# A change to a kernel

A Trainium2 kernel in raw Bass for eight cores. Each change is traced through the code before it is run; then its result is given, and at the end why.

## The inputs

From the reference program:

~~~python
kernel_name = 'mk_prb_d1_jaxref_1024_f09f45'
~~~

The reference program's inputs, by name, type and shape, before any split over the cores:

~~~text
L0_attn_hidden_states: float32 [4, 4096, 1024]
L0_attn_Wq: float32 [1024, 1024]
L0_attn_bq: float32 [1024]
L0_attn_Wk: float32 [1024, 1024]
L0_attn_bk: float32 [1024]
L0_attn_Wv: float32 [1024, 1024]
L0_attn_bv: float32 [1024]
L0_ffn_w1: float32 [4096, 1024]
L0_ffn_b1: float32 [4096]
L0_ffn_w2: float32 [1024, 4096]
L0_ffn_b2: float32 [1024]
L0_ffn_gamma: float32 [1024]
L0_ffn_beta: float32 [1024]
~~~

## The kernel

This version passes the check below. Parts that the changes do not touch are left out, as marked.

~~~python
import contextlib
import math
import numpy as np
import ml_dtypes
import concourse.bass as bass
import concourse.mybir as mybir
from concourse.bass_utils import run_bass_kernel_spmd
F32 = mybir.dt.float32
BF16 = mybir.dt.bfloat16
F16 = mybir.dt.float16
F8 = mybir.dt.float8e4
AF = mybir.ActivationFunctionType
ALU = mybir.AluOpType
AX = mybir.AxisListType
BFDT = ml_dtypes.bfloat16
B, S, H = 4, 4096, 1024
HALF = S // 2
FF = 4096
NT_K = S // 128
NT_Q = HALF // 128
SCORE_SCALE = 2.0 / math.sqrt(512.0)
EPS = 1e-5
MAGIC = 1536.0
MAGIC32 = 12582912.0
MV = 0
RSD = 64
NMR = 96
RS2 = 128
NM2 = 144
RIN = 160
W2A, W2B = 192, 208
A127 = 224
RQ = 240
C0 = 256
MAGP = 260
EB = 262
QM = 264
LS = 265
RL = 266
TOT = 268
MW = 270
SW = 272
HM, HA = 274, 275
SX2 = 276
SC2 = 278
AMX = 280
SX = 282
TR_SLOTS = ((11, 12, 13, 14), (9, 11, 12, 14), (9, 11, 12, 14), (9, 11, 12, 14),
            (1, 3, 4, 6), (1, 3, 4, 6), (1, 3, 4, 6), ())
STAT_SLOTS = ((4, 5, 6, 7), (0, 1, 2, 3, 7, 9, 11), (0, 4, 6, 8, 10), (0, 2, 4, 6, 10, 12),
              (0, 1, 4, 6), (0, 2), (), ())
NORM_SLOTS = ((8,), (4,), (1, 11), (7,), (2,), (3,), (), ())
ABS_SLOTS = ((), (0, 2, 4, 10, 13, 15), (0, 1, 6, 7, 8, 10), (0, 2, 4, 6, 13, 15), (0, 2), (), (), ())
NA = sum(len(v) for v in ABS_SLOTS)
ABS_STEP = (1, 1, 1, 1, 1, 1, 1, 2)
QUANT_STEP = (1, 1, 0, 1, 1, 1, 1, 2)
def build_nc():
    nc = bass.Bass("TRN2", target_bir_lowering=False, detect_race_conditions=False,
                   dynamic_dma_scratch_size=4096)
    d = {}
    for name, shape, dt in [
            ("x_keys", [S, H], F32),
            ("wk_c", [8, 128, H], F32), ("wq_c", [8, 128, H], F32), ("wv_c", [8, 128, H], F32),
            ("bk_c", [128, 8], F32), ("bq_c", [128, 8], F32),
            ("w1_c", [8, 128, 4096], F32), ("w2_c", [8, 128, 4096], F32),
            ("b1_bc", [128, FF], F32), ("bv_bc", [128, H], F32), ("b2_bc", [128, H], F32),
# ... lines 67 to 69 left out
        d[name] = nc.dram_tensor(name, shape, dt, kind="ExternalInput").ap()
    out_d = nc.dram_tensor("out", [HALF, H], F32, kind="ExternalOutput").ap()
    part_d = nc.dram_tensor("partial", [HALF, H], F32).ap()
    q_d = nc.dram_tensor("q_sp", [NT_Q, 128, H], BF16).ap()
    w1q_d = nc.dram_tensor("w1q_sp", [8, 128, 4096], F8).ap()
    w2q_d = nc.dram_tensor("w2q_sp", [8, 128, 4096], F8).ap()
    def wsrc(k):
        t = d["w1_c"] if k < 32 else d["w2_c"]
        return t[(k % 32) // 4, :, (k % 4) * 1024:(k % 4 + 1) * 1024]
    def wdst(k):
        t = w1q_d if k < 32 else w2q_d
        return t[(k % 32) // 4, :, (k % 4) * 1024:(k % 4 + 1) * 1024]
    with contextlib.ExitStack() as es:
        def sb(stk, name, shape, dt):
            return stk.enter_context(nc.sbuf_tensor(name, shape, dt))
        def sem(name):
            return es.enter_context(nc.semaphore(name))
        big0 = sb(es, "big0", [128, 32768], BF16)
        big1 = sb(es, "big1", [128, 32768], BF16)
        tin = [sb(es, f"tin{i}", [128, H], BF16) for i in range(2)]
        identb = sb(es, "identb", [128, 128], BF16)
        st = sb(es, "st", [128, 284], F32)
        wsum = sb(es, "wsum", [128, 64], F32)
        pb = [es.enter_context(nc.psum_tensor(f"pb{i}", [128, 512], F32)) for i in range(8)]
        def stc(i, n=1):
            return st[:, i:i + n]
        with contextlib.ExitStack() as es_a:
            x = [sb(es_a, f"x{i}", [128, H], F32) for i in range(8)]
            xnT = [sb(es_a, f"xnT{i}", [128, 4096], BF16) for i in range(2)]
            wk = sb(es_a, "wk", [128, 8192], BF16)
            tab = [sb(es_a, f"tab{i}", [128, 512], F32) for i in range(4)]
            qst = sb(es_a, "qst", [128, 4096], BF16)
            bk = sb(es_a, "bk", [128, 8], F32)
            bq = sb(es_a, "bq", [128, 8], F32)
            onea = sb(es_a, "onea", [128, 1], F32)
            oneb = sb(es_a, "oneb", [128, 1], F32)
            bst = [sb(es_a, f"bst{i}", [128, 12], F32) for i in range(2)]
            def stage_k(pi):
                return big0[:, 4096 + pi * 2048:4096 + (pi + 1) * 2048].bitcast(F32)
            def stage_q(pi):
                return big1[:, 8192 + pi * 2048:8192 + (pi + 1) * 2048].bitcast(F32)
            def stage_w(u):
                return big0[:, 20480 + (u % 6) * 2048:20480 + (u % 6 + 1) * 2048].bitcast(F32)
            wq = big1[:, 24576:32768]
            qst_v = qst[:].rearrange("p (t f) -> p t f", t=4)
            def mv(t, n):
                return st[:, MV + 2 * t:MV + 2 * (t + n)].rearrange("p (t s) -> p t s", s=2)
            def mean(t, n):
                return mv(t, n)[:, :, 0]
            def var(t, n):
                return mv(t, n)[:, :, 1]
            PB, TB = pb[0:6], pb[6:8]
            a_c = sem("a_identity_loaded")
            a_b = sem("a_biases_loaded")
            a_x = [sem(f"a_x_loaded{i}") for i in range(8)]
            a_wk = [sem(f"a_wk_loaded{i}") for i in range(8)]
            a_wq = [sem(f"a_wq_loaded{i}") for i in range(8)]
            a_wkc = sem("a_wk_cast")
            a_wqc = sem("a_wq_cast")
            a_tab = [sem(f"a_table_loaded{i}") for i in range(4)]
# ... lines 130 to 132 left out
            a_nmr = sem("a_nmr_made")
            a_xn = sem("a_xn_made")
            a_xnv = sem("a_xn_made_dve")
            a_trx = sem("a_xn_transposed")
# ... lines 137 to 139 left out
            a_one = sem("a_one_set")
            a_mm = sem("a_bank_done")
            a_ev = sem("a_bank_evicted")
            a_qsp = [sem(f"a_q_spilled{i}") for i in range(4)]
            a_f2 = sem("a_ffn_norm_step")
            a_r2 = sem("a_ffn_norm_scale_made")
            a_ws = [sem(f"a_w_piece_loaded{i}") for i in range(6)]
            a_ab = sem("a_w_piece_summed")
            a_tin = [sem(f"a_tile_loaded{i}") for i in range(2)]
            def banks(g):
                return 16 if g < 4 else 8
            def bank0(g):
                return 16 * g if g < 4 else 64 + 8 * (g - 4)
            def stat_tile(g, s):
                return 4 + sum(len(v) for v in STAT_SLOTS[:g]) + STAT_SLOTS[g].index(s) if s in STAT_SLOTS[g] else None
            def norm_batch(g, s):
                return 1 + sum(len(v) for v in NORM_SLOTS[:g]) + NORM_SLOTS[g].index(s) if s in NORM_SLOTS[g] else None
            def abs_piece(g, s):
                return sum(len(v) for v in ABS_SLOTS[:g]) + ABS_SLOTS[g].index(s) if s in ABS_SLOTS[g] else None
            def applied(t):
                return t + 1 if t < 4 else t
            with nc.Block("phaseA") as blk:
                @blk.sync
                def _(e):
                    def load_x(t):
                        if t == 11:
                            e.wait_ge(a_xnv, 1)
                        elif 8 <= t:
                            e.wait_ge(a_xn, applied(t - 8))
                        e.dma_start(out=x[t % 8][:], in_=d["x_keys"][t * 128:(t + 1) * 128, :]).then_inc(a_x[t % 8], 16)
                    def load_tab(g, b):
                        if g:
                            e.wait_ge(a_ev, bank0(g) - 8 + 2 * b + 2)
                        e.dma_start(out=tab[b][:], in_=d["rope_c"][4 * g + b]).then_inc(a_tab[b], 16)
                    def load_wk(pi):
                        e.dma_start(out=stage_k(pi), in_=d["wk_c"][pi]).then_inc(a_wk[pi], 16)
                    def load_wq(pi):
                        e.dma_start(out=stage_q(pi), in_=d["wq_c"][pi]).then_inc(a_wq[pi], 16)
                    load_x(0)
                    load_x(1)
                    e.dma_start(out=identb[:], in_=d["ident_b"]).then_inc(a_c, 16)
                    load_x(2)
                    load_x(3)
                    load_wk(0)
                    load_wk(1)
                    e.dma_start(out=bk[:], in_=d["bk_c"]).then_inc(a_b, 16)
                    load_tab(0, 0)
                    load_wk(2)
                    load_wk(3)
                    load_tab(0, 1)
                    load_wk(4)
                    load_wk(5)
                    load_tab(0, 2)
                    load_wk(6)
                    load_wk(7)
                    load_tab(0, 3)
                    e.dma_start(out=bq[:], in_=d["bq_c"]).then_inc(a_b, 16)
                    load_x(4)
                    load_wq(0)
                    load_x(5)
                    load_wq(1)
                    load_x(6)
                    load_wq(2)
                    load_x(7)
                    for pi in range(3, 8):
                        load_wq(pi)
                    for t in range(8, 12):
                        load_x(t)
                    for g in range(7):
                        if 1 <= g <= 2:
                            for j in range(4):
                                load_x(12 + 4 * g + j)
                        for b in range(4):
                            if g == 0:
                                load_x(12 + b)
                            load_tab(g + 1, b)
                            if 2 <= g <= 3:
                                load_x(16 + 4 * g + b)
                @blk.gpsimd
                def _(e):
                    e.memset(onea[:], 1.0).then_inc(a_one, 1)
                    e.wait_ge(a_nmr, 2)
                    for pi in range(8):
                        e.wait_ge(a_wk[pi], 16)
                        e.tensor_copy(wk[:, pi * 1024:(pi + 1) * 1024], stage_k(pi)).then_inc(a_wkc, 1)
                    for pi in range(8):
                        e.wait_ge(a_wq[pi], 16)
                        e.tensor_copy(wq[:, pi * 1024:(pi + 1) * 1024], stage_q(pi)).then_inc(a_wqc, 1)
                    def load_piece(u):
                        if u >= 6:
                            e.wait_ge(a_ab, u - 5)
                        e.dma_start(out=stage_w(u), in_=wsrc(u)).then_inc(a_ws[u % 6], 16)
                    for g in range(5):
                        for s in range(banks(g)):
                            u = abs_piece(g, s)
                            if u is not None and u + 6 < NA:
                                load_piece(u + 6)
                            if g < 4 and s >= 9 and s % 2 == 1:
                                b = (s - 9) // 2
                                e.wait_ge(a_ev, 16 * g + s + 1)
                                e.dma_start(out=q_d[4 * g:4 * g + 4, :, b * 256:(b + 1) * 256].rearrange("t p f -> p t f"),
                                            in_=qst_v[:, :, b * 256:(b + 1) * 256]).then_inc(a_qsp[b], 16)
                        if g == 0:
                            for u in range(6):
                                load_piece(u)
                    for b in range(4):
                        e.wait_ge(a_qsp[b], 16 * 4)
                    for i in range(2):
                        e.dma_start(out=tin[i][:], in_=q_d[i]).then_inc(a_tin[i], 16)
                    e.wait_ge(a_tin[0], 16)
                    e.wait_ge(a_tin[1], 16)
                @blk.tensor
                def _(e):
                    def product(g, s):
                        k = bank0(g) + s
                        pi, own = s % 8, s >= 8
                        bank = PB[k % 6]
                        if k >= 6:
                            e.wait_ge(a_ev, k - 5)
                        if g == 0:
                            e.wait_ge(a_wqc if own else a_wkc, pi + 1)
                        if s == 0:
                            e.wait_ge(a_xnT, 4 * g + 3)
                            if g == 0:
                                e.wait_ge(a_xnTv, 1)
                        w = wq if own else wk
                        for dj in range(8):
                            mm = e.matmul(bank[:], w[:, pi * 1024 + dj * 128:pi * 1024 + (dj + 1) * 128],
                                          xnT[g % 2][:, dj * 512:(dj + 1) * 512], start=(dj == 0), stop=(dj == 7))
                        mm.then_inc(a_mm, 1)
                    def xn_transposes(t):
                        if t == 3:
                            e.wait_ge(a_xnv, 1)
                        else:
                            e.wait_ge(a_xn, applied(t))
                        if t == 4:
                            e.wait_ge(a_xnTv, 1)
                        elif t >= 2:
                            e.wait_ge(a_xnT, t - 1 - (t > 4))
                        dst = TB[t % 2].bitcast(BF16)
                        for j in range(8):
                            tr = e.transpose(dst[:, j * 128:(j + 1) * 128],
                                             big1[:, t * 1024 + j * 128:t * 1024 + (j + 1) * 128], identb[:])
                        tr.then_inc(a_trx, 1)
                    e.wait_ge(a_c, 16)
                    for t in range(4):
                        xn_transposes(t)
                    for g in range(8):
                        for s in range(banks(g)):
                            product(g, s)
                            if s in TR_SLOTS[g]:
                                xn_transposes(4 * g + 4 + TR_SLOTS[g].index(s))
                @blk.vector
                def _(e):
                    nb = 0
                    nf = 0
                    def evict(g, s):
                        k = bank0(g) + s
                        pi, own = s % 8, s >= 8
                        if not own and pi % 2 == 0:
                            e.wait_ge(a_tab[pi // 2], 16 * (g + 1))
                        if g == 1 and s == 0:
                            e.wait_ge(a_wkc, 8)
                        if g == 5 and s == 0:
                            e.wait_ge(a_ab, NA)
                        if own and g and pi % 2 == 0:
                            e.wait_ge(a_qsp[pi // 2], 16 * g)
                        e.wait_ge(a_mm, k + 1)
                        dst = qst_v[:, :, pi * 128:(pi + 1) * 128] if own else big0[:, g * 4096 + pi * 512:g * 4096 + (pi + 1) * 512]
                        e.scalar_tensor_tensor(out=dst, in0=PB[k % 6][:], scalar=(bq if own else bk)[:, pi:pi + 1],
                                               in1=tab[pi // 2][:], op0=ALU.add, op1=ALU.mult).then_inc(a_ev, 1)
                    def row_stats(t):
                        nonlocal nb
                        e.wait_ge(a_x[t % 8], 16 * (t // 8 + 1))
                        for i in range(2):
                            e.bn_stats(bst[t % 2][:, 6 * i:6 * i + 6], x[t % 8][:, 512 * i:512 * i + 512]).then_inc(a_bn, 1)
# ... lines 316 to 318 left out
                    def norm_rin(t, n):
                        nonlocal nb
                        e.wait_ge(a_bn, nb)
                        e.tensor_scalar(out=stc(C0, n), in0=var(t, n), scalar1=EPS, scalar2=None,
                                        op0=ALU.add).then_inc(a_bn, 1)
                        e.wait_ge(a_bn, nb + 1)
                        e.reciprocal(stc(RIN + t, n), stc(C0, n)).then_inc(a_rin, 1)
                        nb += 1
                    def norm_bias(t, n, step):
                        e.wait_ge(a_rsd, step)
                        e.scalar_tensor_tensor(out=stc(NMR + t, n), in0=stc(RSD + t, n), scalar=-1.0, in1=mean(t, n),
                                               op0=ALU.mult, op1=ALU.mult).then_inc(a_nmr, 1)
# ... lines 331 to 339 left out
                    def ffn_bias():
                        e.wait_ge(a_r2, 1)
                        e.scalar_tensor_tensor(out=stc(NM2, 16), in0=stc(RS2, 16), scalar=-1.0, in1=mean(0, 16),
                                               op0=ALU.mult, op1=ALU.mult).then_inc(a_f2, 1)
# ... lines 344 to 346 left out
                    row_stats(2)
                    norm_bias(0, 2, 1)
                    row_stats(3)
                    norm_rin(2, 2)
                    norm_bias(2, 2, 2)
                    e.wait_ge(a_nmr, 2)
                    e.tensor_scalar(out=big1[:, 3 * 1024:4 * 1024], in0=x[3][:], scalar1=stc(RSD + 3),
                                    scalar2=stc(NMR + 3), op0=ALU.mult, op1=ALU.add).then_inc(a_xnv, 1)
                    e.wait_ge(a_trx, 3)
                    e.tensor_copy(xnT[0][:].rearrange("p (j f) -> p j f", j=8)[:, :, 256:384],
                                  TB[0].bitcast(BF16)[:].rearrange("p (j f) -> p j f", j=8)).then_inc(a_xnTv, 1)
                    e.wait_ge(a_b, 32)
                    for g in range(8):
                        for s in range(banks(g)):
                            evict(g, s)
                            t = stat_tile(g, s)
                            if t is not None:
                                row_stats(t)
                            b = norm_batch(g, s)
                            if b is not None:
                                norm_rin(4 * b, 4)
                            b = norm_batch(g, s - 1) if s else None
                            if b is not None:
                                norm_bias(4 * b, 4, b + 2)
                            if g == 6 and s == 1:
                                ffn_norm()
                            if g == 6 and s == 4:
                                ffn_bias()
                @blk.scalar
                def _(e):
                    def norm_sqrt(t, n, step):
                        e.wait_ge(a_rin, step)
                        e.activation(out=stc(RSD + t, n), in_=stc(RIN + t, n), func=AF.Sqrt).then_inc(a_rsd, 1)
                    def apply(t, step):
                        e.wait_ge(a_nmr, step)
                        if t == 8:
                            e.wait_ge(a_wqc, 8)
                        if t == 24:
                            e.wait_ge(a_mm, 64)
                        e.activation(out=big1[:, t * 1024:(t + 1) * 1024], in_=x[t % 8][:], func=AF.Identity,
                                     scale=stc(RSD + t), bias=stc(NMR + t)).then_inc(a_xn, 1)
                    def xnT_evict(t):
                        g = t // 4
                        e.wait_ge(a_trx, t + 1)
                        if g >= 2 and t % 4 == 0:
                            e.wait_ge(a_mm, bank0(g - 1))
                        e.copy(xnT[g % 2][:].rearrange("p (j f) -> p j f", j=8)[:, :, (t % 4) * 128:(t % 4 + 1) * 128],
                               TB[t % 2].bitcast(BF16)[:].rearrange("p (j f) -> p j f", j=8)).then_inc(a_xnT, 1)
                    e.wait_ge(a_one, 1)
                    e.activation(out=oneb[:], in_=onea[:], func=AF.Sqrt).then_inc(a_wrm, 1)
                    norm_sqrt(0, 2, 1)
                    apply(0, 1)
                    apply(1, 1)
                    norm_sqrt(2, 2, 2)
                    xnT_evict(0)
                    apply(2, 2)
                    xnT_evict(1)
                    xnT_evict(3)
                    for g in range(8):
                        for s in range(banks(g)):
                            b = norm_batch(g, s)
                            if b is not None:
                                norm_sqrt(4 * b, 4, b + 2)
                            for j in range(4):
                                b = norm_batch(g, s - 1 - j) if s - 1 - j >= 0 else None
                                if b is not None:
                                    apply(4 * b + j, b + 2)
                            if s in TR_SLOTS[g]:
                                xnT_evict(4 * g + 4 + TR_SLOTS[g].index(s))
                            u = abs_piece(g, s)
                            if u is not None:
                                e.wait_ge(a_ws[u % 6], 16 * (u // 6 + 1))
                                e.activation(out=stage_w(u), in_=stage_w(u), func=AF.Abs,
                                             accum_out=wsum[:, u:u + 1]).then_inc(a_ab, 1)
                            if g == 6 and s == 2:
                                e.wait_ge(a_f2, 4)
                                e.activation(out=stc(RS2, 16), in_=stc(W2B, 16), func=AF.Sqrt).then_inc(a_r2, 1)
        with contextlib.ExitStack() as es_b:
            wv = sb(es_b, "wv", [128, 8192], BF16)
            fb = sb(es_b, "fb", [128, 4096], F32)
            pr = sb(es_b, "pr", [128, 4096], BF16)
            pt = sb(es_b, "pt", [128, 4096], BF16)
            ob = sb(es_b, "ob", [128, H], BF16)
            obT = sb(es_b, "obT", [128, H], BF16)
            xr = [sb(es_b, f"xr{i}", [128, H], F32) for i in range(2)]
            bb = sb(es_b, "bb", [128, H], F32)
            stg = sb(es_b, "stg", [128, 5120], F32)
            onesf = sb(es_b, "onesf", [128, 128], F32)
            mx8 = sb(es_b, "mx8", [128, 8], F32)
            lp = [sb(es_b, f"lp{i}", [128, 8], F32) for i in range(2)]
            prh = pr.bitcast(F16)
            wst = [stg[:, i * 1024:(i + 1) * 1024] for i in range(4)]
# ... lines 439 to 445 left out
            b1s = [big0[:, c * 4096 + 2048:c * 4096 + 3072].bitcast(F32) for c in range(8)]
            w2s = [big1[:, c * 4096:c * 4096 + 2048].bitcast(F8) for c in range(8)]
            FB, OB = pb[0:4], [pb[4:6], pb[6:8]]
            p_bb = sem("p_bias_loaded")
            p_bbs = sem("p_bias_summed")
            p_one = sem("p_ones_set")
            p_in = [sem(f"p_tile_loaded{i}") for i in range(2)]
            p_x = [sem(f"p_residual_loaded{i}") for i in range(2)]
            p_xa = sem("p_residual_biased")
            p_st = [sem(f"p_residual_stored{i}") for i in range(2)]
            p_ws = [sem(f"p_stage_loaded{i}") for i in range(4)]
            p_wvc = sem("p_wv_cast")
            p_abA = sem("p_abs_summed_act")
            p_abV = sem("p_abs_summed_dve")
            p_tot = sem("p_total_made")
            p_bc = sem("p_total_broadcast")
            p_mw = sem("p_scales_made")
            p_q1 = sem("p_w_rounded")
            p_q2 = sem("p_w_clipped")
            p_wq = sem("p_w_quantized")
            p_sp = [sem(f"p_w_spilled{i}") for i in range(2)]
            p_w1 = [sem(f"p_w1_loaded{i}") for i in range(8)]
            p_w2 = [sem(f"p_w2_loaded{i}") for i in range(8)]
# ... lines 469 to 489 left out
            p_mag = sem("p_magic_set")
            p_gb = sem("p_gamma_beta_loaded")
            p_l2 = [sem(f"p_ffn_row_loaded{i}") for i in range(2)]
            p_ln = sem("p_ffn_row_normed")
            p_gm = sem("p_ffn_row_scaled")
            p_bt = sem("p_ffn_row_shifted")
            p_am = sem("p_ffn_row_max_step")
            p_rs = sem("p_ffn_row_scale_made")
            p_qx = sem("p_ffn_row_rounded")
            p_cx = sem("p_ffn_row_centred")
            def abs_chunks(i, c):
                if not 1 <= i <= 5:
                    return []
                k0 = NA + 9 * (i - 1) + sum(ABS_STEP[:c])
                return [k for k in range(k0, k0 + ABS_STEP[c]) if k < 64]
            def quant_chunks(i, c):
                if not 6 <= i <= 13:
                    return []
                k0 = 8 * (i - 6) + sum(QUANT_STEP[:c])
                return list(range(k0, k0 + QUANT_STEP[c]))
            with nc.Block("pipeline") as blk:
                @blk.sync
                def _(e):
                    def transpose(t, c):
                        if t < 16:
                            e.wait_ge(p_ex, 8 * t + c + 1)
                        else:
                            e.wait_ge(p_ce, 8 * (t - 16) + c + 1)
                        if t:
                            e.wait_ge(p_pv, 8 * (t - 1) + c + 1)
                        e.dma_start_transpose(
                            out=pt[:, c * 512:(c + 1) * 512].rearrange("p (s q) -> p s q", s=4),
                            in_=pr[:, c * 512:(c + 1) * 512]).then_inc(p_tr[c], 16)
                    def load_x(t):
                        e.dma_start(out=xr[t % 2][:], in_=d["x_keys"][t * 128:(t + 1) * 128, :]).then_inc(p_x[t % 2], 16)
                    e.dma_start(out=bb[:], in_=d["bv_bc"]).then_inc(p_bb, 16)
                    e.dma_start(out=xr[0][:], in_=d["b2_bc"]).then_inc(p_bb, 16)
                    load_x(1)
                    for i in range(32):
                        if i + 2 < 16:
                            t = i + 2
                            e.wait_ge(p_f, 8 * i + 8)
                            e.dma_start(out=tin[t % 2][:], in_=q_d[t]).then_inc(p_in[t % 2], 16)
                        for c in range(8):
                            transpose(i, c)
                        if i == 0:
                            e.wait_ge(p_bbs, 1)
                            load_x(0)
                        if 2 <= i < 16:
                            e.wait_ge(p_st[i % 2], 16 * (i // 2))
                            load_x(i)
                        if i >= 16:
                            j = i - 16
                            e.wait_ge(p_st[j % 2], 16 * (8 + j // 2))
                            e.dma_start(out=xr[j % 2][:], in_=part_d[j * 128:(j + 1) * 128, :]).then_inc(p_x[j % 2], 16)
                        if 16 <= i + 2 < 32:
                            t = i + 2
                            e.wait_ge(p_f, 8 * i + 8)
                            e.wait_ge(p_cx, t - 15)
                            for h in range(2):
                                e.dma_start_transpose(
                                    out=tin[t % 2][:, h * 512:(h + 1) * 512].rearrange("p (s q) -> p s q", s=4),
                                    in_=xqb[t % 2][:, h * 512:(h + 1) * 512]).then_inc(p_in[t % 2], 16)
                        if i >= 17:
                            j = i - 17
                            e.wait_ge(p_od, 2 * j + 2)
                            e.dma_start(out=out_d[j * 128:(j + 1) * 128, :], in_=xr[j % 2][:]).then_inc(p_st[j % 2], 16)
                        if 1 <= i <= 16:
                            t = i - 1
                            e.wait_ge(p_wev, 2 * t + 2)
                            e.dma_start(out=part_d[t * 128:(t + 1) * 128, :], in_=xr[t % 2][:]).then_inc(p_st[t % 2], 16)
                    for h in range(2):
                        e.wait_ge(p_od, 31 + h)
                        e.dma_start(out=out_d[15 * 128:16 * 128, h * 512:(h + 1) * 512],
                                    in_=xr[1][:, h * 512:(h + 1) * 512]).then_inc(p_st[1], 16)
                    e.wait_ge(p_st[0], 16 * 16)
                    e.wait_ge(p_st[1], 16 * 17)
                @blk.gpsimd
                def _(e):
                    def stage(u):
                        src = d["wv_c"][u] if u < 8 else wsrc(NA + u - 8) if u < 72 - NA else wsrc(u - 72 + NA)
                        e.dma_start(out=wst[u % 4], in_=src).then_inc(p_ws[u % 4], 16)
                    for u in range(4):
                        stage(u)
                    e.memset(stc(MAGP), MAGIC).then_inc(p_mag, 1)
                    e.memset(onesf[:], 1.0).then_inc(p_one, 1)
                    for u in range(8):
                        e.wait_ge(p_ws[u % 4], 16 * (u // 4 + 1))
                        e.tensor_copy(wv[:, u * 1024:(u + 1) * 1024], wst[u % 4]).then_inc(p_wvc, 1)
                        e.wait_ge(p_wvc, u + 1)
                        stage(u + 4)
                    for k in range(NA, 64):
                        if k % 2:
                            e.wait_ge(p_abV, (k - NA) // 2 + 1)
                        else:
                            e.wait_ge(p_abA, (k - NA) // 2 + 1)
                        stage(8 + k - NA + 4)
                    def load_row(f):
                        e.dma_start(out=l2[f % 2], in_=d["x_keys"][f * 128:(f + 1) * 128, :]).then_inc(p_l2[f % 2], 16)
                    for k in range(64):
                        e.wait_ge(p_q2, k + 1)
                        if k < 60:
                            stage(72 - NA + k + 4)
                        if k == 60:
                            e.dma_start(out=gamma, in_=d["gamma_bc"]).then_inc(p_gb, 16)
                        if k == 61:
                            e.dma_start(out=beta, in_=d["beta_bc"]).then_inc(p_gb, 16)
                        if k >= 62:
                            load_row(k - 62)
                        e.wait_ge(p_wq, k + 1)
                        e.dma_start(out=wdst(k), in_=wof[k % 2]).then_inc(p_sp[k % 2], 16)
                    def load_w1(c):
                        e.wait_ge(p_f, 8 * 15 + c + 1)
                        e.dma_start(out=w1s[c], in_=w1q_d[c]).then_inc(p_w1[c], 16)
                        e.dma_start(out=b1s[c], in_=d["b1_bc"][:, c * 512:(c + 1) * 512]).then_inc(p_w1[c], 16)
                    def load_w2(c):
                        e.wait_ge(p_pv, 8 * 15 + c + 1)
                        e.dma_start(out=w2s[c], in_=w2q_d[c]).then_inc(p_w2[c], 16)
                    e.wait_ge(p_gb, 32)
                    e.wait_ge(p_sp[0], 16 * 32)
                    e.wait_ge(p_sp[1], 16 * 32)
                    for c in range(4):
                        load_w1(c)
                    for f in range(16):
                        e.wait_ge(p_ln, f + 1)
                        e.tensor_tensor(out=l2[f % 2], in0=l2[f % 2], in1=gamma, op=ALU.mult).then_inc(p_gm, 1)
                        e.wait_ge(p_gm, f + 1)
                        e.tensor_tensor(out=l2[f % 2], in0=l2[f % 2], in1=beta, op=ALU.add).then_inc(p_bt, 1)
                        if f + 2 < 16:
                            e.wait_ge(p_qx, f + 1)
                            load_row(f + 2)
                        if f == 1:
                            for c in range(4, 8):
                                load_w1(c)
                            load_w2(0)
                        if f == 2:
                            for c in range(1, 8):
                                load_w2(c)
                @blk.tensor
                def _(e):
                    def front(t, c):
                        k = 8 * t + c
                        if k >= 4:
                            e.wait_ge(p_fev, k - 3)
                        if c == 0 and 2 <= t < 16:
                            e.wait_ge(p_in[t % 2], 16 * (t // 2))
                        if c == 0 and t >= 16:
                            e.wait_ge(p_in[t % 2], 112 + 32 * (t // 2 - 7))
                        if t == 16:
                            e.wait_ge(p_w1[c], 32)
                        for j in range(8):
                            mm = e.matmul(FB[k % 4][:], tin[t % 2][:, j * 128:(j + 1) * 128],
                                          (big0[:, c * 4096 + j * 512:c * 4096 + (j + 1) * 512] if t < 16
                                           else w1s[c][:, j * 512:(j + 1) * 512]),
                                          start=(j == 0), stop=(j == 7))
                        mm.then_inc(p_f, 1)
# ... lines 646 to 673 left out
                        dst = OB[t % 2][1].bitcast(BF16)
                        for j in range(8):
                            tr = e.transpose(dst[:, j * 128:(j + 1) * 128], ob[:, j * 128:(j + 1) * 128], identb[:])
                        tr.then_inc(p_otr, 1)
                    def out_product(t, h):
                        e.wait_ge(p_ot, t + 1)
                        if t == 0:
                            e.wait_ge(p_wvc, 8)
                        for j in range(8):
                            mm = e.matmul(OB[t % 2][h][:], obT[:, j * 128:(j + 1) * 128],
                                          wv[:, j * 1024 + h * 512:j * 1024 + (h + 1) * 512],
                                          start=(j == 0), stop=(j == 7))
                        mm.then_inc(p_wvm, 1)
                    for i in range(-1, 32):
# ... lines 688 to 712 left out
                def _(e):
# ... lines 714 to 717 left out
                    def row_scale(t):
# ... lines 719 to 728 left out
                        if f >= 2:
                            e.wait_ge(p_qx, f - 1)
                        e.reciprocal(stc(SX + f % 2), stc(A127 + f)).then_inc(p_rs, 1)
                        e.tensor_scalar(out=stc(RQ + f), in0=stc(A127 + f), scalar1=stc(MW), scalar2=None,
                                        op0=ALU.mult).then_inc(p_am, 1)
                        na += 3
                    def row_centre(t):
                        f = t - 16
                        e.wait_ge(p_qx, f + 1)
                        e.tensor_scalar(out=xqb[f % 2], in0=xqf[f % 2], scalar1=-MAGIC, scalar2=None,
                                        op0=ALU.add).then_inc(p_cx, 1)
# ... lines 740 to 790 left out
                    def centre(t, c):
                        e.wait_ge(p_qz, 8 * (t - 16) + c + 1)
                        e.tensor_scalar(out=pr[:, c * 512:(c + 1) * 512], in0=prh[:, c * 512:(c + 1) * 512],
                                        scalar1=-MAGIC, scalar2=None, op0=ALU.add).then_inc(p_ce, 1)
                    def softmax_sum(t):
                        nonlocal nl
                        e.wait_ge(p_ex, 8 * t + 8)
                        e.reduce_sum(stc(LS), lp[t % 2][:], axis=AX.X).then_inc(p_l, 1)
                        e.wait_ge(p_l, nl + 1)
                        e.reciprocal(stc(RL + t % 2), stc(LS)).then_inc(p_l, 1)
                        nl += 2
                    def abs_sum(k):
                        u = 8 + k - NA
                        e.wait_ge(p_ws[u % 4], 16 * (u // 4 + 1))
                        e.reduce_sum(wsum[:, k:k + 1], wst[u % 4], axis=AX.X, apply_absolute_value=True).then_inc(p_abV, 1)
                    def quantize(k):
                        u = 72 - NA + k
                        e.wait_ge(p_ws[u % 4], 16 * (u // 4 + 1))
                        e.tensor_scalar(out=wst[u % 4], in0=wst[u % 4], scalar1=stc(SW + (k >= 32)), scalar2=MAGIC32,
                                        op0=ALU.mult, op1=ALU.add).then_inc(p_q1, 1)
                        e.wait_ge(p_q1, k + 1)
                        if k:
                            e.wait_ge(p_wq, k)
                        e.tensor_scalar(out=wob, in0=wst[u % 4], scalar1=-MAGIC32, scalar2=-1.0,
                                        op0=ALU.add, op1=ALU.max).then_inc(p_q2, 1)
                        e.wait_ge(p_q2, k + 1)
                        if k >= 2:
                            e.wait_ge(p_sp[k % 2], 16 * (k // 2))
                        e.tensor_scalar(out=wof[k % 2], in0=wob, scalar1=1.0, scalar2=None,
                                        op0=ALU.min, saturate=False).then_inc(p_wq, 1)
# ... lines 821 to 825 left out
                    for i in range(-1, 32):
# ... lines 827 to 829 left out
                        for c in range(8):
# ... lines 831 to 862 left out
                            if c == 0:
                                if i == 6:
                                    e.wait_ge(p_abA, 32 - NA // 2)
                                    e.wait_ge(p_abV, 32 - NA // 2)
                                    e.reduce_sum(stc(TOT, 2), wsum[:].rearrange("p (a k) -> p a k", a=2),
                                                 axis=AX.X).then_inc(p_tot, 1)
# ... lines 869 to 917 left out
                def _(e):
# ... lines 919 to 927 left out
                    def out_evict(t):
# ... lines 929 to 932 left out
                        for h in range(2):
                            e.activation(out=ob[:, h * 512:(h + 1) * 512], in_=OB[t % 2][h][:], func=AF.Identity,
                                         scale=stc(RL + t % 2)).then_inc(p_oa, 1)
                    def quant(t, c):
                        e.wait_ge(p_sx, t - 15)
                        e.wait_ge(p_tr[c], 16 * t)
                        e.activation(out=prh[:, c * 512:(c + 1) * 512], in_=fb[:, c * 512:(c + 1) * 512], func=AF.Identity,
                                     scale=stc(SX2 + t % 2), bias=stc(MAGP)).then_inc(p_qz, 1)
                    def gelu(t, c):
                        e.wait_ge(p_fev, 8 * t + c + 1)
                        e.activation(out=fb[:, c * 512:(c + 1) * 512], in_=fb[:, c * 512:(c + 1) * 512],
                                     func=AF.Gelu).then_inc(p_ge, 1)
                    def abs_sum(k):
                        u = 8 + k - NA
                        e.wait_ge(p_ws[u % 4], 16 * (u // 4 + 1))
                        if k > NA:
                            e.wait_ge(p_abA, (k - NA) // 2)
                        e.activation(out=wob, in_=wst[u % 4], func=AF.Abs,
                                     accum_out=wsum[:, k:k + 1]).then_inc(p_abA, 1)
                    def row_norm(t):
                        f = t - 16
                        e.wait_ge(p_l2[f % 2], 16 * (f // 2 + 1))
                        e.activation(out=l2[f % 2], in_=l2[f % 2], func=AF.Identity, scale=stc(RS2 + f),
                                     bias=stc(NM2 + f)).then_inc(p_ln, 1)
                    def row_round(t):
# ... lines 958 to 962 left out
                        if f == 1:
                            e.wait_ge(p_sp[0], 16 * 32)
                            e.wait_ge(p_sp[1], 16 * 32)
                        if f >= 2:
                            e.wait_ge(p_in[f % 2], 112 + 32 * (f // 2))
                        e.activation(out=xqf[f % 2], in_=l2[f % 2], func=AF.Identity, scale=stc(SX + f % 2),
                                     bias=stc(MAGP)).then_inc(p_qx, 1)
                    e.activation(out=lp[1][:, 0:1], in_=stc(MV), func=AF.Exp, scale=0.0).then_inc(p_wrm, 1)
                    for i in range(32):
                        if i < 16:
# ... lines 973 to 1007 left out
_NC_CACHE = []
def kernel(**inputs):
    X = np.ascontiguousarray(np.asarray(inputs["L0_attn_hidden_states"],
# ... lines 1011 to 1014 left out
    bq = np.asarray(inputs["L0_attn_bq"], dtype=np.float32)
    bk = np.asarray(inputs["L0_attn_bk"], dtype=np.float32)
# ... lines 1017 to 1025 left out
    def feature_chunks(w):
        return np.ascontiguousarray(w.T[:, perm].reshape(8, 128, 8, 128).transpose(2, 1, 0, 3).reshape(8, 128, H))
# ... lines 1028 to 1050 left out
        order = np.roll(np.arange(S), -hh * HALF)
        tabs = sincos[order].reshape(8, 512, 4, 128).transpose(0, 2, 3, 1).reshape(32, 128, 512)
        in_maps.append(dict(shared, x_keys=np.ascontiguousarray(X[b][order]), rope_c=np.ascontiguousarray(tabs)))
# ... lines 1054 to 1063 left out
~~~

## The check

Each version is built for the chip and then run in the instruction-level simulator with its race detector on. The run must end, and the outputs must be finite and agree with the reference within bounds. A version can fail by a data race, a semaphore race, a deadlock, NaN or inf, wrong values, a read of memory that it has not written, or a refusal by the build. The simulator fills memory that was never written with NaN and refuses most reads of bytes that still belong to an earlier tile.

## Change 1, to the kernel above

~~~diff
--- before.py
+++ after.py
@@ -50,7 +50,7 @@
 STAT_SLOTS = ((4, 5, 6, 7), (0, 1, 2, 3, 7, 9, 11), (0, 4, 6, 8, 10), (0, 2, 4, 6, 10, 12),
               (0, 1, 4, 6), (0, 2), (), ())
 NORM_SLOTS = ((8,), (4,), (1, 11), (7,), (2,), (3,), (), ())
-ABS_SLOTS = ((), (0, 2, 4, 10, 13, 15), (0, 1, 6, 7, 8, 10), (0, 2, 4, 6, 13, 15), (0, 2), (), (), ())
+ABS_SLOTS = ((), (), (0, 1, 6, 7, 8, 10), (0, 2, 4, 6, 13, 15), (0, 2), (), (), ())
 NA = sum(len(v) for v in ABS_SLOTS)
 ABS_STEP = (1, 1, 1, 1, 1, 1, 1, 2)
 QUANT_STEP = (1, 1, 0, 1, 1, 1, 1, 2)
@@ -90,11 +90,13 @@
         identb = sb(es, "identb", [128, 128], BF16)
         st = sb(es, "st", [128, 284], F32)
         wsum = sb(es, "wsum", [128, 64], F32)
+        wv = sb(es, "wv", [128, 8192], BF16)
         pb = [es.enter_context(nc.psum_tensor(f"pb{i}", [128, 512], F32)) for i in range(8)]
         def stc(i, n=1):
             return st[:, i:i + n]
         with contextlib.ExitStack() as es_a:
-            x = [sb(es_a, f"x{i}", [128, H], F32) for i in range(8)]
+            x = [wv[:, i * 2048:(i + 1) * 2048].bitcast(F32) for i in range(4)]
+            x += [sb(es_a, f"x{i}", [128, H], F32)[:] for i in range(4, 8)]
             xnT = [sb(es_a, f"xnT{i}", [128, 4096], BF16) for i in range(2)]
             wk = sb(es_a, "wk", [128, 8192], BF16)
             tab = [sb(es_a, f"tab{i}", [128, 512], F32) for i in range(4)]
@@ -120,7 +122,8 @@
                 return mv(t, n)[:, :, 1]
             PB, TB = pb[0:6], pb[6:8]
             a_c = sem("a_identity_loaded")
-            a_b = sem("a_biases_loaded")
+            a_bk = sem("a_key_bias_loaded")
+            a_bq = sem("a_query_bias_loaded")
             a_x = [sem(f"a_x_loaded{i}") for i in range(8)]
             a_wk = [sem(f"a_wk_loaded{i}") for i in range(8)]
             a_wq = [sem(f"a_wq_loaded{i}") for i in range(8)]
@@ -143,6 +146,7 @@
             a_qsp = [sem(f"a_q_spilled{i}") for i in range(4)]
             a_f2 = sem("a_ffn_norm_step")
             a_r2 = sem("a_ffn_norm_scale_made")
+            a_wv = sem("a_wv_loaded")
             a_ws = [sem(f"a_w_piece_loaded{i}") for i in range(6)]
             a_ab = sem("a_w_piece_summed")
             a_tin = [sem(f"a_tile_loaded{i}") for i in range(2)]
@@ -166,7 +170,7 @@
                             e.wait_ge(a_xnv, 1)
                         elif 8 <= t:
                             e.wait_ge(a_xn, applied(t - 8))
-                        e.dma_start(out=x[t % 8][:], in_=d["x_keys"][t * 128:(t + 1) * 128, :]).then_inc(a_x[t % 8], 16)
+                        e.dma_start(out=x[t % 8], in_=d["x_keys"][t * 128:(t + 1) * 128, :]).then_inc(a_x[t % 8], 16)
                     def load_tab(g, b):
                         if g:
                             e.wait_ge(a_ev, bank0(g) - 8 + 2 * b + 2)
@@ -182,7 +186,8 @@
                     load_x(3)
                     load_wk(0)
                     load_wk(1)
-                    e.dma_start(out=bk[:], in_=d["bk_c"]).then_inc(a_b, 16)
+                    e.dma_start(out=bk[:], in_=d["bk_c"]).then_inc(a_bk, 16)
+                    e.dma_start(out=bq[:], in_=d["bq_c"]).then_inc(a_bq, 16)
                     load_tab(0, 0)
                     load_wk(2)
                     load_wk(3)
@@ -193,7 +198,6 @@
                     load_wk(6)
                     load_wk(7)
                     load_tab(0, 3)
-                    e.dma_start(out=bq[:], in_=d["bq_c"]).then_inc(a_b, 16)
                     load_x(4)
                     load_wq(0)
                     load_x(5)
@@ -239,15 +243,20 @@
                                 e.wait_ge(a_ev, 16 * g + s + 1)
                                 e.dma_start(out=q_d[4 * g:4 * g + 4, :, b * 256:(b + 1) * 256].rearrange("t p f -> p t f"),
                                             in_=qst_v[:, :, b * 256:(b + 1) * 256]).then_inc(a_qsp[b], 16)
-                        if g == 0:
-                            for u in range(6):
-                                load_piece(u)
+                                if g == 1 and b < 3:
+                                    load_piece(2 * b)
+                                    load_piece(2 * b + 1)
+                    for j in range(4):
+                        e.wait_ge(a_xn, applied(24 + j))
+                        for u in range(2 * j, 2 * j + 2):
+                            e.dma_start(out=wv[:, u * 1024:(u + 1) * 1024], in_=d["wv_c"][u]).then_inc(a_wv, 16)
                     for b in range(4):
                         e.wait_ge(a_qsp[b], 16 * 4)
                     for i in range(2):
                         e.dma_start(out=tin[i][:], in_=q_d[i]).then_inc(a_tin[i], 16)
                     e.wait_ge(a_tin[0], 16)
                     e.wait_ge(a_tin[1], 16)
+                    e.wait_ge(a_wv, 16 * 8)
                 @blk.tensor
                 def _(e):
                     def product(g, s):
@@ -350,12 +359,13 @@
                     norm_rin(2, 2)
                     norm_bias(2, 2, 2)
                     e.wait_ge(a_nmr, 2)
-                    e.tensor_scalar(out=big1[:, 3 * 1024:4 * 1024], in0=x[3][:], scalar1=stc(RSD + 3),
+                    e.tensor_scalar(out=big1[:, 3 * 1024:4 * 1024], in0=x[3], scalar1=stc(RSD + 3),
                                     scalar2=stc(NMR + 3), op0=ALU.mult, op1=ALU.add).then_inc(a_xnv, 1)
                     e.wait_ge(a_trx, 3)
                     e.tensor_copy(xnT[0][:].rearrange("p (j f) -> p j f", j=8)[:, :, 256:384],
                                   TB[0].bitcast(BF16)[:].rearrange("p (j f) -> p j f", j=8)).then_inc(a_xnTv, 1)
-                    e.wait_ge(a_b, 32)
+                    e.wait_ge(a_bk, 16)
+                    e.wait_ge(a_bq, 16)
                     for g in range(8):
                         for s in range(banks(g)):
                             evict(g, s)
@@ -383,7 +393,7 @@
                             e.wait_ge(a_wqc, 8)
                         if t == 24:
                             e.wait_ge(a_mm, 64)
-                        e.activation(out=big1[:, t * 1024:(t + 1) * 1024], in_=x[t % 8][:], func=AF.Identity,
+                        e.activation(out=big1[:, t * 1024:(t + 1) * 1024], in_=x[t % 8], func=AF.Identity,
                                      scale=stc(RSD + t), bias=stc(NMR + t)).then_inc(a_xn, 1)
                     def xnT_evict(t):
                         g = t // 4
@@ -422,7 +432,6 @@
                                 e.wait_ge(a_f2, 4)
                                 e.activation(out=stc(RS2, 16), in_=stc(W2B, 16), func=AF.Sqrt).then_inc(a_r2, 1)
         with contextlib.ExitStack() as es_b:
-            wv = sb(es_b, "wv", [128, 8192], BF16)
             fb = sb(es_b, "fb", [128, 4096], F32)
             pr = sb(es_b, "pr", [128, 4096], BF16)
             pt = sb(es_b, "pt", [128, 4096], BF16)
@@ -454,7 +463,6 @@
             p_xa = sem("p_residual_biased")
             p_st = [sem(f"p_residual_stored{i}") for i in range(2)]
             p_ws = [sem(f"p_stage_loaded{i}") for i in range(4)]
-            p_wvc = sem("p_wv_cast")
             p_abA = sem("p_abs_summed_act")
             p_abV = sem("p_abs_summed_dve")
             p_tot = sem("p_total_made")
@@ -498,9 +506,9 @@
             p_qx = sem("p_ffn_row_rounded")
             p_cx = sem("p_ffn_row_centred")
             def abs_chunks(i, c):
-                if not 1 <= i <= 5:
+                if not 0 <= i <= 5:
                     return []
-                k0 = NA + 9 * (i - 1) + sum(ABS_STEP[:c])
+                k0 = NA + 9 * i + sum(ABS_STEP[:c])
                 return [k for k in range(k0, k0 + ABS_STEP[c]) if k < 64]
             def quant_chunks(i, c):
                 if not 6 <= i <= 13:
@@ -567,29 +575,24 @@
                 @blk.gpsimd
                 def _(e):
                     def stage(u):
-                        src = d["wv_c"][u] if u < 8 else wsrc(NA + u - 8) if u < 72 - NA else wsrc(u - 72 + NA)
+                        src = wsrc(NA + u) if u < 64 - NA else wsrc(u - 64 + NA)
                         e.dma_start(out=wst[u % 4], in_=src).then_inc(p_ws[u % 4], 16)
                     for u in range(4):
                         stage(u)
                     e.memset(stc(MAGP), MAGIC).then_inc(p_mag, 1)
                     e.memset(onesf[:], 1.0).then_inc(p_one, 1)
-                    for u in range(8):
-                        e.wait_ge(p_ws[u % 4], 16 * (u // 4 + 1))
-                        e.tensor_copy(wv[:, u * 1024:(u + 1) * 1024], wst[u % 4]).then_inc(p_wvc, 1)
-                        e.wait_ge(p_wvc, u + 1)
-                        stage(u + 4)
                     for k in range(NA, 64):
                         if k % 2:
                             e.wait_ge(p_abV, (k - NA) // 2 + 1)
                         else:
                             e.wait_ge(p_abA, (k - NA) // 2 + 1)
-                        stage(8 + k - NA + 4)
+                        stage(k - NA + 4)
                     def load_row(f):
                         e.dma_start(out=l2[f % 2], in_=d["x_keys"][f * 128:(f + 1) * 128, :]).then_inc(p_l2[f % 2], 16)
                     for k in range(64):
                         e.wait_ge(p_q2, k + 1)
                         if k < 60:
-                            stage(72 - NA + k + 4)
+                            stage(64 - NA + k + 4)
                         if k == 60:
                             e.dma_start(out=gamma, in_=d["gamma_bc"]).then_inc(p_gb, 16)
                         if k == 61:
@@ -605,26 +608,38 @@
                     def load_w2(c):
                         e.wait_ge(p_pv, 8 * 15 + c + 1)
                         e.dma_start(out=w2s[c], in_=w2q_d[c]).then_inc(p_w2[c], 16)
-                    e.wait_ge(p_gb, 32)
-                    e.wait_ge(p_sp[0], 16 * 32)
-                    e.wait_ge(p_sp[1], 16 * 32)
-                    for c in range(4):
-                        load_w1(c)
-                    for f in range(16):
+                    def shape_row(f):
                         e.wait_ge(p_ln, f + 1)
                         e.tensor_tensor(out=l2[f % 2], in0=l2[f % 2], in1=gamma, op=ALU.mult).then_inc(p_gm, 1)
                         e.wait_ge(p_gm, f + 1)
                         e.tensor_tensor(out=l2[f % 2], in0=l2[f % 2], in1=beta, op=ALU.add).then_inc(p_bt, 1)
+                    def next_row(f):
+                        e.wait_ge(p_qx, f - 1)
+                        load_row(f)
+                    e.wait_ge(p_sp[0], 16 * 16)
+                    e.wait_ge(p_sp[1], 16 * 16)
+                    for c in range(4):
+                        load_w1(c)
+                    e.wait_ge(p_gb, 32)
+                    shape_row(0)
+                    load_w1(4)
+                    shape_row(1)
+                    load_w1(5)
+                    next_row(2)
+                    load_w1(6)
+                    load_w1(7)
+                    next_row(3)
+                    e.wait_ge(p_sp[0], 16 * 32)
+                    e.wait_ge(p_sp[1], 16 * 32)
+                    load_w2(0)
+                    shape_row(2)
+                    for c in range(1, 8):
+                        load_w2(c)
+                    next_row(4)
+                    for f in range(3, 16):
+                        shape_row(f)
                         if f + 2 < 16:
-                            e.wait_ge(p_qx, f + 1)
-                            load_row(f + 2)
-                        if f == 1:
-                            for c in range(4, 8):
-                                load_w1(c)
-                            load_w2(0)
-                        if f == 2:
-                            for c in range(1, 8):
-                                load_w2(c)
+                            next_row(f + 2)
                 @blk.tensor
                 def _(e):
                     def front(t, c):
@@ -677,8 +692,6 @@
                         tr.then_inc(p_otr, 1)
                     def out_product(t, h):
                         e.wait_ge(p_ot, t + 1)
-                        if t == 0:
-                            e.wait_ge(p_wvc, 8)
                         for j in range(8):
                             mm = e.matmul(OB[t % 2][h][:], obT[:, j * 128:(j + 1) * 128],
                                           wv[:, j * 1024 + h * 512:j * 1024 + (h + 1) * 512],
@@ -800,11 +813,11 @@
                         e.reciprocal(stc(RL + t % 2), stc(LS)).then_inc(p_l, 1)
                         nl += 2
                     def abs_sum(k):
-                        u = 8 + k - NA
+                        u = k - NA
                         e.wait_ge(p_ws[u % 4], 16 * (u // 4 + 1))
                         e.reduce_sum(wsum[:, k:k + 1], wst[u % 4], axis=AX.X, apply_absolute_value=True).then_inc(p_abV, 1)
                     def quantize(k):
-                        u = 72 - NA + k
+                        u = 64 - NA + k
                         e.wait_ge(p_ws[u % 4], 16 * (u // 4 + 1))
                         e.tensor_scalar(out=wst[u % 4], in0=wst[u % 4], scalar1=stc(SW + (k >= 32)), scalar2=MAGIC32,
                                         op0=ALU.mult, op1=ALU.add).then_inc(p_q1, 1)
@@ -943,7 +956,7 @@
                         e.activation(out=fb[:, c * 512:(c + 1) * 512], in_=fb[:, c * 512:(c + 1) * 512],
                                      func=AF.Gelu).then_inc(p_ge, 1)
                     def abs_sum(k):
-                        u = 8 + k - NA
+                        u = k - NA
                         e.wait_ge(p_ws[u % 4], 16 * (u // 4 + 1))
                         if k > NA:
                             e.wait_ge(p_abA, (k - NA) // 2)
~~~

### Trace

1. Hunks in order.
- `ABS_SLOTS[1]` is emptied, so NA goes from 0+6+6+6+2 = 20 to 0+0+6+6+2 = 14.
- `wv` (16 KiB per partition) moves to the outer stack. `x[0..3]` become F32 views of it and `x[4..7]` keep tensors.
- `a_b` splits into `a_bk` and `a_bq`, and the `bq` load moves earlier.
- A new `a_wv` counts eight gpsimd loads into `wv`.
- The first six `load_piece` calls move to g = 1, s = 9, 11, 13.
- `p_wvc`, the casts through `wst` and the PE wait go.
- `abs_chunks` starts at i = 0; stage numbers become `k - NA` and `64 - NA + k`.
- The gpsimd tail is reordered around `shape_row`, `next_row`, `load_w1` and `load_w2`.

2. Space. Phase A trades four x tensors (4 × 4096 B) for `wv` (16384 B). Phase B still holds one `wv`. Neither total changes.

3. Aliasing of x and wv. View j covers elements 2048j to 2048j+2047 of `wv`, exactly the pieces 2j and 2j+1. Could a load of `wv` overtake the last x reader? Slot j last holds tile 24+j. The ACT count after tile 24 is 24, since tile 3 is done by DVE, and `applied(24) = 24`. `apply` waits on `a_nmr`, which follows the statistics through `a_rin` and `a_rsd`. Thus `e.wait_ge(a_xn, applied(24 + j))` covers both readers. Tile 27 needs 27 in the same way.

4. Cast by DMA. `wv_c` is F32 and `wv` BF16, and the load is issued from gpsimd. The Trainium skill's "DMA: Bandwidth & Descriptors" page allows a casting DMA only from GpSimd, so the engine is legal. The only wait on `a_wv` is for all 128, which no subset of the eight loads reaches. It stands before the phase block ends, so PE reads `wv` after it.

5. Biases. `bk` and `bq` each have their own semaphore, and DVE waits 16 on each before `evict`. Closed.

6. Phase A pieces. Pieces 0..5 run on ACT at g = 2, 6..11 at g = 3, and 12, 13 at g = 4. Piece 0 is loaded after `a_ev >= 26`, which needs no evictions later than g = 1. Is there a cycle at g = 2, s = 0? `load_piece(6)` waits `a_ab >= 1`, which ACT gives at (2, 0) from a piece already loaded. At s = 10 piece 11 waits for 6, and ACT reaches piece 5 at (2, 10) after the transposes at s = 9. PE's product (2, 9) needs `a_ev >= 36`, and DVE's waits there concern spills of g = 1, already issued. Piece 13, at (3, 2), waits for 8, which is piece 7 at (3, 2). `e.wait_ge(a_ab, NA)` at g = 5 asks for 14, and 14 arrive. No cycle.

7. `stage_w` spans big0 from 20480 to 32767. `stage_k` ends at 20480. Evictions reach 20480 only at g = 5, after that wait.

8. Stage counts in the pipeline. Absolute sums take k = 14..63, u = 0..49. `abs_chunks` at i = 0..5 yields 14 + 9i onwards, and i = 5 ends past 63. There are 25 even and 25 odd chunks, which equals `32 - NA // 2 = 25`. At k = 14 gpsimd waits `p_abA >= 1` and stages u = 4; at k = 63 it waits `p_abV >= 25` and stages u = 53. Quantizing chunk k uses u = 50 + k, so 50..53 are the first four. These counts agree.

9. Slots at the end of quantizing. In the passing code u = 72 - 20 + k, so k = 60, 61, 62, 63 free slots 112 % 4 = 0, 1, 2, 3. Now u = 50 + k, so k = 60 frees slot 110 % 4 = 2, k = 61 slot 3, k = 62 slot 0 and k = 63 slot 1. What do the unchanged lines load there? At k = 60, `e.dma_start(out=gamma, ...)`; at 61 `beta`; at 62 and 63 `l2[0]` and `l2[1]`, each behind `e.wait_ge(p_q2, k + 1)` in place of a refill.

10. Where do `gamma`, `beta` and `l2` live? Their definitions are left out. The printed allocations of phase B name no tensor for them, and all three are used as ready-made APs. Each needs 1024 F32 columns, four together 4096, which is the size of the four `wst` slots. The last 1024 columns of `stg` match `wob` plus two `wof`. big0 and big1 hold attention data until tile 15; `fb`, `pr`, `pt`, `xr` and `bb` are in use. The guard by `p_q2` is the guard of `wst` slots, so these names are taken to lie over `wst`, with `gamma` in slot 0 and `beta` in slot 1 as the old freeing order fits. The diff leaves these definitions alone. Had they been written in terms of NA, they would follow; that line is not printed.

11. Under the fixed placement, take k = 60. Slot 0 holds u = 112, chunk 62, staged after `p_q2 >= 59`. gpsimd passes `p_q2 >= 61` and starts `gamma` into slot 0. DVE's `quantize(62)` waits only `p_ws[0]`, then reads and rewrites slot 0 before its own `p_q2`. Nothing orders the DMA with it. At k = 61 `beta` meets chunk 63 in slot 1 alike. In addition `p_sp` and `p_gb` waits come later and give no order. `l2[0]` at k = 62 goes to slot 2, freed by chunk 60, which is harmless.

12. Tail order. `p_sp >= 256` on both covers the spills of k < 32, the w1 half: `quantize` lets one spill per semaphore be in flight. `load_w1(4)` before `shape_row(1)` needs `p_f >= 125`, front(15, 4), which belongs to tile 15. `next_row(2)` waits `p_qx >= 1` and `next_row(3)` waits 2. All spills are awaited before `load_w2(0)`. The later `load_w2` calls need `p_pv` up to 128, and `next_row(4)` waits for them; the parts of PE and DVE that set this pace are partly left out, and the printed waits show no cycle.

13. Weighing. The aliasing of `wv`, the counts and the tail close. What remains is the slot rotation from NA % 4 = 0 to 2 against fixed aliases of `gamma` and `beta`, met on every schedule where the placement is as inferred. The forecast is a data race on `stg`; the doubt is the unprinted definition.

Verdict before the run: it fails with a data race (chance of passing: 36 in 100).

### Result

The version failed with a data race.

~~~text
RaceCondition: Single-core race (core 0)
WRITE(stg) without proper synchronization with prior op WRITE(stg) that updates p_stage_loaded0 to 464, but this WRITE only waited on p_stage_loaded0 >= 448. Both are SDMA packets (numbered per (queue, engine) ring, over the whole run, in the order their producers registered them): prior is packets on SWDGE queue 0 (qPoolDynamic) engines 0,1,2,3,4,5,6,7,8,9,10,11,12,13,14,15 (#210 on engine 0); current is packets on SWDGE queue 0 (qPoolDynamic) engines 0,1,2,3,4,5,6,7,8,9,10,11,12,13,14,15 (#214 on engine 0): same ring (engine 0), but no packet from #210 up to (not including) #214 carries DMB  [cut]
Prior Instruction I-3492 :  PL DMACopy out=[dt.float32@stg_set:[[5120, 128], [1, 1024]]] in=[dt.float32@w2_c_set+3672064:[[4096, 128], [1, 1024]]] queue=qPoolDynamic mode=Copy oob_is_err=True cce_op=AluOpType.bypass single_packet=False ant_dge_precooked=False  update:S[p_stage_loaded0]+=16
Current Instruction I-3500 :  PL DMACopy out=[dt.float32@stg_set:[[5120, 128], [1, 1024]]] in=[dt.float32@gamma_bc_set:[[1024, 128], [1, 1024]]] queue=qPoolDynamic mode=Copy oob_is_err=True cce_op=AluOpType.bypass single_packet=False ant_dge_precooked=False  update:S[p_gamma_beta_loaded]+=16
~~~

## Trying a fix

Step 11 found it. Slot 0's load 29 (464 = 16 × 29) is its u = 112, chunk 62, I-3492; I-3500 is `gamma` at `stg` column 0, ordered only after 448, load 28. The message is cut after "DMB". The four loads must follow the new freeing order 2, 3, 0, 1.

~~~diff
--- before.py
+++ after.py
@@ -594,10 +594,10 @@
                         if k < 60:
                             stage(64 - NA + k + 4)
-                        if k == 60:
+                        if k == 60 or k == 61:
+                            load_row(k - 60)
+                        if k == 62:
                             e.dma_start(out=gamma, in_=d["gamma_bc"]).then_inc(p_gb, 16)
-                        if k == 61:
+                        if k == 63:
                             e.dma_start(out=beta, in_=d["beta_bc"]).then_inc(p_gb, 16)
-                        if k >= 62:
-                            load_row(k - 62)
                         e.wait_ge(p_wq, k + 1)
                         e.dma_start(out=wdst(k), in_=wof[k % 2]).then_inc(p_sp[k % 2], 16)
~~~

Chunks 60 to 63 free slots 2, 3, 0, 1. `gamma` is confirmed in slot 0; the old freeing order makes slot 1 likely for `beta` and slots 2 and 3 for `l2`. Each load then follows its slot's last reader, and the counts on `p_gb` and `p_l2` stay. The remaining risk is an `l2` placed elsewhere, or a fault hidden in the reordered tail, whose partners on DVE and ACT are partly left out. Chance of passing: 80 in 100.

The patched version passed the check.

The run confirms the new order of the four loads, though not on a chip, where the patched version was not run. The patch cures the fault and keeps all of the change: `gamma` and `beta` start two chunks later, the first rows two earlier. "The four loads must follow" is too strong: an NA divisible by 4 restores the old order. Slots for `beta` and `l2` were inferred from left-out lines; another remainder of NA needs new guards.

## Why change 1 failed

The rule is the detector's: a write to `stg` must be ordered after the earlier reads and writes of the same columns. In the passing code 72 - NA + k was 52 + k, a multiple of 4 at k = 60, so the wait for `p_q2` at k = 60 itself freed slot 0 for `gamma`.

A run of the failing version on the chip could go wrong too. The Trainium skill's DMA page says that one queue does not order two DMAs' writes, and `quantize(62)` may still read and rewrite slot 0 after `gamma` starts: weights or `gamma` can be spoiled (not run).

The trace in hindsight. Steps 9 and 11 decided the case and hold. Step 11 names the DVE accesses as the other party; the message names the two DMA writes, from the same missing order.

Step 10 rested on left-out definitions. The result settles that `gamma` starts at slot 0 of `stg`. The places of `beta` and `l2` stay inferred, and the pass of the patched version agrees with them. The second fault, `beta` on chunk 63 in slot 1, is likely but not in the message; in the patched version `beta` waits for chunk 63 itself. The pass also bears out steps 3, 6 and 12, whose reordered tail the first fault could have hidden.

To carry over. When a change moves the base of a count that picks a ring slot by remainder, recompute which chunk frees each slot where later loads reuse the ring at fixed places, and compare it with the wait before each such load.
